# LoRA-adapted layers, then paged-cache attention with rotary embedding and output projection

A Trainium2 kernel in raw Bass, and a series of changes to it. Each change is traced through the code, then its result is given.

Three adapter layers run first for eight batch entries, and their transposed results are stored to `xt_dram`. The main loop then walks 64 units, one per key head and batch entry: the tensor engine projects query, key and value for the next unit while it scores, turns probabilities and sums values for the present one. The main loop's matmul operands are kept as a rounded high part and a low remainder, written by the scalar and vector engines, with gpsimd making some of the low parts, gathering cached rows and splitting weights. The weights stand in two halves of `w_hi` and `w_lo`, refilled chunk by chunk through `w_raw`, while `x_s` and `k_raw` are single buffers. Hand-overs between engines, and most of those between dependent instructions of one engine, go by semaphores, which in the main loop count units, heads or chunks.

## The inputs

The reference program's inputs, by name, type and shape:

~~~text
x: float32 [8, 128, 512]
itok_B_0_23: int32 [8]
itok_B_0_15: int32 [8]
itok_B_3_7: int32 [8]
itok_Bx16_0_63: int32 [8, 16]
itok_B_207_1644: int32 [8]
L0_cond_W: float32 [512, 512]
L0_cond_b: float32 [512]
L0_cond_lora_As: float32 [32, 512, 16]
L0_cond_lora_Bs: float32 [32, 16, 512]
L1_cond_weight: float32 [16, 512, 512]
L2_cond_A: float32 [8, 512, 16]
L2_cond_B: float32 [8, 16, 512]
L3_cond_Wq: float32 [4096, 512]
L3_cond_Wk: float32 [1024, 512]
L3_cond_Wv: float32 [1024, 512]
L3_cond_Wo: float32 [512, 4096]
L3_cond_q_norm_w: float32 [128]
L3_cond_k_norm_w: float32 [128]
L3_cond_k_cache: float32 [64, 32, 8, 128]
L3_cond_v_cache: float32 [64, 32, 8, 128]
~~~

## The kernel

This version passes the check below. Parts that the changes do not touch are left out, as marked.

~~~python
from contextlib import ExitStack
import numpy as np
import concourse.bass as bass
from concourse import mybir
ALU = mybir.AluOpType
ACT = mybir.ActivationFunctionType
F32 = mybir.dt.float32
F32R = mybir.dt.float32r
I32 = mybir.dt.int32
P = 128
B = 8
HID = 512
KT = HID // P
RANK = 16
SLOTS0, SLOTS1, SLOTS2 = 32, 16, 8
HQ, HK, D = 32, 8, 128
GROUP = HQ // HK
PAGES, PSIZE, NPP = 64, 32, 16
CACHE = NPP * PSIZE
CCH = CACHE // P
CH = CCH + 1
KEYS = CACHE + P
ROWS_PER_PAGE = PSIZE // CCH
UNITS = HK * B
WQKV = GROUP * D + 2 * D
WCOLS = KT * WQKV + GROUP * HID
WCH = WCOLS // B
AHEAD = B + 1
THETA = 10000.0
EPS = 1e-06
SCALE = 1.0 / float(np.sqrt(D))
LORA_SCALE = 2.0
NEG = -1e30
TWO_PI = 2.0 * np.pi
TURN_A = 6.28125
TURN_B = float(np.float32(np.round((TWO_PI - TURN_A) * 2.0**21) / 2.0**21))
TURN_C = float(TWO_PI - TURN_A - TURN_B)
ROUND_MAGIC = 1.5 * 2.0**23
PI_BELOW = float(np.nextafter(np.float32(np.pi), np.float32(0.0)))
def build(nc, x, x_t, ids0, ids1, ids2, table, lens, w0_t, bias0, lora_a, lora_b, w1_t, w2_b, w2_a,
          w_qkvo, q_norm, k_norm, k_rows, v_rows, inv_freq, row_in_table, ident_in, out):
    ctx = ExitStack()
    with ctx:
        def sem(name):
            return ctx.enter_context(nc.semaphore(name))
        def sb(name, shape, dt=F32, scope=ctx):
            return scope.enter_context(nc.sbuf_tensor(name, shape, dt))
        def pb(name, shape, scope=ctx):
            return scope.enter_context(nc.psum_tensor(name, shape, F32))
# ... lines 50 to 66 left out
        xt_dram = nc.dram_tensor("xt_split", [B, P, 2, HID], F32).ap()
# ... lines 68 to 72 left out
        def w_home(chunk):
            return ((chunk >> 3) & 1) * WCOLS + (chunk & 7) * WCH
        w_hi_flat = w_hi[:, :, :].rearrange("p s c -> p (s c)")
        w_lo_flat = w_lo[:, :, :].rearrange("p s c -> p (s c)")
        def weight_high(copy, chunk, raw):
            return copy(w_hi_flat[:, bass.ds(w_home(chunk), WCH)], raw)
        def weight_low(chunk, raw):
            hi = w_hi_flat[:, bass.ds(w_home(chunk), WCH)]
            lo = w_lo_flat[:, bass.ds(w_home(chunk), WCH)]
            return nc.gpsimd.tensor_tensor(lo, raw, hi.bitcast(F32), ALU.subtract)
        with ExitStack() as p1:
            def slot(s):
                return s % 2
            def turns_of_slot(i, s):
                return i + s // 2 + 1
# ... lines 88 to 132 left out
            def psem(name):
                return ctx.enter_context(nc.semaphore(name))
# ... lines 135 to 143 left out
            t2_done, t2_out, h2_done, h2_out = (psem(s) for s in ("t2_done", "t2_out", "h2_done", "h2_out"))
            l2_done, x3_out, y_out, t3_done = (psem(s) for s in ("l2_done", "x3_out", "y_out", "t3_done"))
            t3_hi, t3_lo, xt_stored = (psem(s) for s in ("t3_hi", "t3_lo", "xt_stored"))
            tab8_set, pool_step, arg_set, trig_done, tables_set = (
                psem(s) for s in ("tab8_set", "pool_step", "arg_set", "trig_done", "tables_set"))
            w_first_in = [psem(f"w_first_in_{which}") for which in ("even", "odd")]
            def one(t, at):
                return t[bass.ds(at, 1)].rearrange("a p k r -> p (a k) r") if len(t.shape) == 4 else t[bass.ds(at, 1)].rearrange("a p c -> (a p) c")
        with ExitStack() as p2:
            rot_a = sb("rot_a", [P, GROUP + 1, D], scope=p2)
            rot_b = sb("rot_b", [P, GROUP + 1, D], scope=p2)
            rot = sb("rot", [P, GROUP + 1, D], scope=p2)
            key_sum = sb("key_sum", [P, D], scope=p2)
            junk = sb("junk", [P, GROUP + 1, D], scope=p2)
            sq = sb("sq", [P, GROUP + 1], scope=p2)
            var = sb("var", [P, GROUP + 1], scope=p2)
            rstd = sb("rstd", [P, GROUP + 1], scope=p2)
            q_gain = sb("q_gain", [P, GROUP], scope=p2)
            kt_hi = sb("kt_hi", [P, KEYS], F32R, scope=p2)
            kt_lo = sb("kt_lo", [P, KEYS], F32R, scope=p2)
            qt_hi = sb("qt_hi", [P, GROUP * P], F32R, scope=p2)
            qt_lo = sb("qt_lo", [P, GROUP * P], F32R, scope=p2)
            v_hi = sb("v_hi", [P, CH, D], F32R, scope=p2)
            v_lo = sb("v_lo", [P, CH, D], F32R, scope=p2)
            prob = sb("prob", [P, GROUP, KEYS], scope=p2)
            pt_hi = sb("pt_hi", [P, CH, GROUP * P], F32R, scope=p2)
            pt_lo = sb("pt_lo", [P, CH, GROUP * P], F32R, scope=p2)
            ot_hi = sb("ot_hi", [P, GROUP * P], F32R, scope=p2)
            ot_lo = sb("ot_lo", [P, GROUP * P], F32R, scope=p2)
            mask = sb("mask", [P, KEYS], scope=p2)
            low = sb("low", [P, GROUP], scope=p2)
            total = sb("total", [P, GROUP], scope=p2)
            inv = sb("inv", [P, GROUP], scope=p2)
# ... lines 177 to 181 left out
            def psem(name):
                return ctx.enter_context(nc.semaphore(name))
# ... lines 184 to 195 left out
            out_proj, y_added, out_in = psem("out_proj"), psem("y_added"), psem("out_in")
            MIDDLE = KEYS - (512 - P)
            CUTS = ((KEYS - MIDDLE, KEYS), (0, KEYS - MIDDLE)), ((0, MIDDLE), (MIDDLE, KEYS))
            def score_slot(h):
                return P + (h % 2) * KEYS
            with nc.Block() as block:
                @block.sync
                def _(sp):
# ... lines 204 to 246 left out
                    def layers(i, s, input_next=True, weights_next=True, first=False, start=False):
                        if input_next:
                            first_input(i, s + 2)
                        if weights_next:
                            second_weights(i, s + 1, first=start)
                        third_adapter(i, s, first=first)
# ... lines 253 to 258 left out
                    layers(B // 2 - 1, 1, input_next=False, weights_next=False)
                    sp.wait_ge(xt_stored, 16)
                    sp.dma_start(x_s[:, :, :].bitcast(F32), xt_dram[0:1, :, :, :].rearrange("a p s c -> p (a s) c")).then_inc(x_s_in, 16)
                    def step(n, weights, last, finished):
                        if not last:
                            sp.wait_ge(kv_proj, n + 1)
                            sp.nop(nofuse=True)
                            sp.dma_start(x_s[:, :, :].bitcast(F32), xt_dram[bass.ds((n + 1) & 7, 1), :, :, :].rearrange("a p s c -> p (a s) c")).then_inc(x_s_in, 16)
                        if weights:
                            sp.wait_ge(w_split, n + AHEAD)
                            sp.dma_start(w_raw[:, 0, :], w_qkvo[bass.ds(n + AHEAD, 1), :, :].rearrange("a p c -> p (a c)")).then_inc(w_raw_in, 16)
                        if finished:
                            sp.wait_ge(y_added, n)
                            sp.nop(nofuse=True)
                            sp.dma_start(out[bass.ds((n - 1) & 7, 1), :, :].rearrange("a p c -> p (a c)"),
                                         y[:, bass.ds((n - 1) & 7, 1), :].rearrange("p a c -> p (a c)")).then_inc(out_in, 16)
                    sp.wait_ge(xt_stored, 32)
                    step(0, True, False, False)
                    sp.wait_ge(xt_stored, 16 * B)
                    with sp.Fori(1, UNITS - AHEAD) as n:
                        step(n, True, False, False)
                    with sp.Fori(UNITS - AHEAD, UNITS - B + 1) as n:
                        step(n, False, False, False)
# ... lines 282 to 287 left out
                def _(pool):
                    steps = [0]
                    def step(ins):
                        steps[0] += 1
                        ins.then_inc(pool_step, 1)
                        pool.wait_ge(pool_step, steps[0])
                    nc.gpsimd.iota(pos[:, :], [[1, CCH], [CCH, P]], base=0, channel_multiplier=0,
                                   allow_small_or_imprecise_dtypes=True)
# ... lines 296 to 352 left out
                    def gather(row, raw, rows, arrived):
                        pool.nop(nofuse=True)
                        nc.gpsimd.indirect_dma_start(
                            raw[:, :], None, rows, bass.IndirectOffsetOnAxis(row[:, 0:1], axis=0)).then_inc(arrived, 16)
                    def next_rows(u):
                        pool.wait_ge(v_in, 16 * u)
                        pool.wait_ge(k_in, 16 * u)
                        pool.nop(nofuse=True)
                        nc.gpsimd.tensor_copy(row_s[:, :], row_id[:, bass.ds(u, 1)]).then_inc(row_set, 1)
                        pool.wait_ge(row_set, u + 1)
                    def next_keys(u):
                        pool.wait_ge(kc_turned, u)
                        next_rows(u)
                        gather(row_s, k_raw, k_rows, k_in)
                    def sum_queries(u, first=False):
                        pool.wait_ge(q_rotated, u + 1)
                        if not first:
                            pool.wait_ge(rot_turned, u)
                        nc.gpsimd.tensor_tensor(rot[:, 0:GROUP, :], rot_a[:, 0:GROUP, :], rot_b[:, 0:GROUP, :], ALU.add).then_inc(q_summed, 1)
                    def norm_factors(u):
                        pool.wait_ge(var_done, u + 1)
                        nc.gpsimd.tensor_tensor(rstd[:, :], var[:, :], neg_half[:, :], ALU.pow).then_inc(rstd_done, 1)
                    def step(n, weights, keys, last):
                        vl = v_lo[:, 0:CCH, :].rearrange("p c d -> p (c d)")
                        vh = v_hi[:, 0:CCH, :].rearrange("p c d -> p (c d)")
                        pool.wait_ge(v_hi_out, n + 1)
                        nc.gpsimd.tensor_tensor(vl, v_raw[:, :], vh.bitcast(F32), ALU.subtract).then_inc(v_split, 1)
                        if not last:
                            pool.wait_ge(v_split, n + 1)
                            gather(row_s, v_raw, v_rows, v_in)
                        if not last:
                            sum_queries(n + 1)
                            norm_factors(n + 1)
                        if keys:
                            next_keys(n + 2)
                        if weights:
                            pool.wait_ge(w_rounded, n + AHEAD + 1)
                            weight_low(n + AHEAD, w_raw[:, 0, :]).then_inc(w_split, 1)
                    sum_queries(0, first=True)
                    norm_factors(0)
                    next_keys(1)
                    with pool.Fori(0, UNITS - AHEAD) as n:
                        step(n, True, True, False)
                    with pool.Fori(UNITS - AHEAD, UNITS - 2) as n:
                        step(n, False, True, False)
                    step(UNITS - 2, False, False, False)
                    step(UNITS - 1, False, False, True)
                @block.scalar
                def _(act):
                    def copy(dst, src):
                        return nc.scalar.activation(dst, src, ACT.Copy)
                    act.dma_start(ids[:, 0, :], ids0).then_inc(ids_in, 16)
                    def input_high(i, s, first=False):
                        act.wait_ge(xt_in[slot(s)], 16 * turns_of_slot(i, s))
                        if not first:
                            act.wait_ge(base_done, 2 * i + s)
                        copy(xbt_hi[:, :], xbt[:, slot(s), :]).then_inc(xt_hi_out, 1)
                    def lora_high(e, first=False):
                        act.wait_ge(h0_done, e + 1)
# ... lines 412 to 429 left out
                    def third_turned(e, first=False):
                        act.wait_ge(t3_done, e + 1)
                        if not first:
                            act.wait_ge(xt_stored, 16 * e)
                        copy(x3t[:, 0, :], ps_t3[:, :]).then_inc(t3_hi, 1)
# ... lines 435 to 437 left out
                    def layers(i, s, t2=True, t1=True, stored=True, h0_next=True, input_next=True, first=False, second=False):
                        t = 2 * i + s
                        if t2:
                            second_turned(t - 1, first=second)
                        if t1:
                            first_turned(t, first=first)
                        if stored:
                            store(t - 2)
                        if t2:
                            second_low_rank(t - 1, first=second)
                        if h0_next:
                            lora_high(t + 1)
                        if input_next:
                            input_high(i, s + 2)
                        if t2:
                            third_turned(t - 1, first=second)
# ... lines 454 to 470 left out
                    def copy(dst, src):
                        return nc.scalar.activation(dst, src, ACT.Copy)
# ... lines 473 to 480 left out
                    def key_squares(u):
                        act.wait_ge(kv_proj, u + 1)
                        square(ps_kv[:, 0:D], GROUP)
                    def scale_key(u):
                        act.wait_ge(key_summed, u + 1)
                        act.wait_ge(rstd_done, u + 1)
                        nc.scalar.activation(rot[:, GROUP, :], key_sum[:, :], ACT.Copy, scale=rstd[:, GROUP:GROUP + 1]).then_inc(key_scaled, 1)
                    def cached_high(u, first=False):
                        act.wait_ge(kc_turned, u + 1)
                        if not first:
                            act.wait_ge(scores, GROUP * u)
                        copy(kt_hi[:, 0:CACHE], ps_ring[:, 0, :]).then_inc(kc_hi_out, 1)
                    def rotated_high(u):
                        act.wait_ge(rot_turned, u + 1)
                        copy(qt_hi[:, :], ps_q[:, :])
                        copy(kt_hi[:, CACHE:KEYS], ps_kv[:, 2 * D:3 * D]).then_inc(qt_hi_out, 1)
                    def out_high(u):
                        act.wait_ge(pv_done, u + 1)
                        copy(ot_hi[:, :], ps_o[:, :]).then_inc(ot_hi_out, 1)
                    def exps(n, h):
                        act.wait_ge(low_done, GROUP * n + h + 1)
                        nc.scalar.activation(prob[:, h, :], prob[:, h, :], ACT.Exp, bias=low[:, h:h + 1], scale=-1.0,
                                             accum_out=total[:, h:h + 1]).then_inc(exp_done, 1)
                    def normalize(n, h):
                        act.wait_ge(inv_done, GROUP * n + h + 1)
                        nc.scalar.activation(prob[:, h, :], prob[:, h, :], ACT.Copy, scale=inv[:, h:h + 1]).then_inc(prob_done, 1)
                    def chunk_high(n, c, bank):
                        act.wait_ge(p_turned, CH * n + c + 1)
                        copy(pt_hi[:, c, :], ps_ring[:, bank, :]).then_inc(pt_hi_out, 1)
                    def step(n, last, first=False):
                        if not first:
                            out_high(n - 1)
                        exps(n, 0)
                        exps(n, 1)
                        act.wait_ge(kv_proj, n + 1)
                        copy(v_hi[:, CCH, :], ps_kv[:, D:2 * D]).then_inc(vn_hi_out, 1)
                        normalize(n, 0)
                        normalize(n, 1)
                        if not last:
                            cached_high(n + 1)
                        exps(n, 2)
                        exps(n, 3)
                        normalize(n, 2)
                        normalize(n, 3)
                        if not last:
                            query_squares(n + 1, (0, 1))
                        chunk_high(n, 0, 1)
                        chunk_high(n, 1, 0)
                        if not last:
                            query_squares(n + 1, (2, 3))
                            key_squares(n + 1)
                        chunk_high(n, 2, 1)
                        if not last:
                            scale_key(n + 1)
                        chunk_high(n, 3, 0)
                        chunk_high(n, 4, 1)
                        if not last:
                            rotated_high(n + 1)
                    store(B - 2)
                    second_turned(B - 1)
                    query_squares(0, range(GROUP), first=True)
                    key_squares(0)
                    second_low_rank(B - 1)
                    cached_high(0, first=True)
                    scale_key(0)
                    rotated_high(0)
                    third_turned(B - 1)
                    store(B - 1)
                    step(0, False, first=True)
                    with act.Fori(1, UNITS - 1) as n:
                        step(n, False)
                    step(UNITS - 1, True)
                    out_high(UNITS - 1)
                @block.tensor
                def _(pe):
                    def turn(dst, src, done):
                        for k in range(KT):
                            mm = nc.tensor.transpose(dst[:, k * P:(k + 1) * P], src[:, k * P:(k + 1) * P], ident[:, :])
                        mm.then_inc(done, 1)
                    def three(dst, lhs, rhs, first, final):
                        (lh, ll), (rh, rl) = lhs, rhs
                        nc.tensor.matmul(dst, lh, rh, start=first, stop=False)
                        nc.tensor.matmul(dst, lh, rl, start=False, stop=False)
                        return nc.tensor.matmul(dst, ll, rh, start=False, stop=final)
# ... lines 565 to 601 left out
                    def layers(i, s, l0=True, l1=True, l2=True, second=False):
                        t = 2 * i + s
                        if l2:
                            pe.wait_ge(x2_out, t)
                            turn(ps_t2, x2[:, slot(s - 1), :], t2_done)
                        if l1:
                            pe.wait_ge(x1_out, t + 1)
                            turn(ps_t1, x1[:, slot(s), :], t1_done)
                        if l0:
                            base(t + 1)
                        if l2:
                            layer_2_in(i, s - 1)
                        if l0:
                            lora_in(i, s + 1)
                        if l1:
                            layer_1(i, s)
                        if l2:
                            layer_2_out(t - 1, slot(s - 1))
                        if l0:
                            lora_out(t + 1, slot(s + 1))
                        if l2:
                            pe.wait_ge(x3_out, t)
                            if not second:
                                pe.wait_ge(t3_lo, t - 1)
                            turn(ps_t3, x3, t3_done)
# ... lines 627 to 639 left out
                    def weight_rows(unit, at, size):
                        home = ((unit >> 3) & 1) * WCOLS + at
                        return w_hi_flat[:, bass.ds(home, size)], w_lo_flat[:, bass.ds(home, size)]
                    def project(dst, u, at, size, ks=range(KT)):
                        for k in ks:
                            xs = x_s[:, 0, k * P:(k + 1) * P], x_s[:, 1, k * P:(k + 1) * P]
                            mm = three(dst, xs, weight_rows(u, k * WQKV + at, size), k == 0, k == KT - 1)
                        return mm
                    def project_queries(u, first=False):
                        pe.wait_ge(x_s_in, 16 * (u + 1))
                        if not first:
                            pe.wait_ge(w_split, ((u >> 3) << 3) + B)
                            pe.wait_ge(qt_lo_out, u)
                        project(ps_q[:, :], u, 0, GROUP * D, (0, 1))
                    def project_queries_rest(u):
                        project(ps_q[:, :], u, 0, GROUP * D, (2, 3)).then_inc(q_proj, 1)
                    def project_new_key(u, first=False):
                        if not first:
                            pe.wait_ge(vn_lo_out, u)
                        project(ps_kv[:, 0:2 * D], u, GROUP * D, 2 * D, (0,))
                    def project_new_key_rest(u):
                        project(ps_kv[:, 0:2 * D], u, GROUP * D, 2 * D, (1, 2, 3)).then_inc(kv_proj, 1)
                    def turn_cached(u):
                        pe.wait_ge(k_in, 16 * (u + 1))
                        for c in range(CCH):
                            mm = nc.tensor.transpose(ps_ring[:, 0, c * P:(c + 1) * P], k_raw[:, c * D:(c + 1) * D], ident[:, :])
                        mm.then_inc(kc_turned, 1)
                    def turn_rotated(u):
                        pe.wait_ge(q_summed, u + 1)
                        pe.wait_ge(key_scaled, u + 1)
                        for h in range(GROUP):
                            nc.tensor.transpose(ps_q[:, h * P:(h + 1) * P], rot[:, h, :], ident[:, :])
                        nc.tensor.transpose(ps_kv[:, 2 * D:3 * D], rot[:, GROUP, :], ident[:, :]).then_inc(rot_turned, 1)
                    def score_pair(n, pair):
                        pe.wait_ge(low_done, GROUP * n + 2 * pair)
                        heads = 2 * pair, 2 * pair + 1
                        def part(h, piece):
                            lo, hi = CUTS[h % 2][piece]
                            q = qt_hi[:, h * P:(h + 1) * P], qt_lo[:, h * P:(h + 1) * P]
                            return three(ps_s[:, score_slot(h) + lo:score_slot(h) + hi], q,
                                         (kt_hi[:, lo:hi], kt_lo[:, lo:hi]), True, True)
                        for h in heads:
                            part(h, 0)
                        for h in heads:
                            part(h, 1).then_inc(scores, 1)
                    def put_out(u):
                        pe.wait_ge(ot_lo_out, u + 1)
                        for h in range(GROUP):
                            ot = ot_hi[:, h * P:(h + 1) * P], ot_lo[:, h * P:(h + 1) * P]
                            mm = three(ps_o[:, :], ot, weight_rows(u, KT * WQKV + h * HID, HID), h == 0, h == GROUP - 1)
                        mm.then_inc(out_proj, 1)
                    def turn_probs(n, c, bank):
                        for h in range(GROUP):
                            if c == 0:
                                pe.wait_ge(prob_done, GROUP * n + h + 1)
                            mm = nc.tensor.transpose(ps_ring[:, bank, h * P:(h + 1) * P], prob[:, h, c * P:(c + 1) * P], ident[:, :])
                        mm.then_inc(p_turned, 1)
                    def values(n, c):
                        pe.wait_ge(pt_lo_out, CH * n + c + 1)
                        mm = three(ps_o[:, :], (v_hi[:, c, :], v_lo[:, c, :]), (pt_hi[:, c, :], pt_lo[:, c, :]),
                                   c == 0, c == CH - 1)
                        if c == CH - 1:
                            mm.then_inc(pv_done, 1)
                    def step(n, last, first=False):
                        pe.wait_ge(qt_lo_out, n + 1)
                        pe.wait_ge(kc_lo_out, n + 1)
                        score_pair(n, 0)
                        if not last:
                            project_queries(n + 1)
                            turn_cached(n + 1)
                        score_pair(n, 1)
                        if not last:
                            project_queries_rest(n + 1)
                        if not first:
                            put_out(n - 1)
                        if not last:
                            project_new_key(n + 1)
                        turn_probs(n, 0, 1)
                        pe.wait_ge(kc_lo_out, n + 1 if last else n + 2)
                        turn_probs(n, 1, 0)
                        if not last:
                            project_new_key_rest(n + 1)
                        pe.wait_ge(v_split, n + 1)
                        pe.wait_ge(vn_lo_out, n + 1)
                        if not first:
                            pe.wait_ge(y_added, n)
                        pe.wait_ge(pt_lo_out, CH * n + 1)
                        turn_probs(n, 2, 1)
                        values(n, 0)
                        pe.wait_ge(pt_lo_out, CH * n + 2)
                        turn_probs(n, 3, 0)
                        values(n, 1)
                        pe.wait_ge(pt_lo_out, CH * n + 3)
                        turn_probs(n, 4, 1)
                        if not last:
                            turn_rotated(n + 1)
                        values(n, 2)
                        values(n, 3)
                        values(n, 4)
                    pe.wait_ge(w_split, B)
                    project_queries(0, first=True)
                    project_queries_rest(0)
                    project_new_key(0, first=True)
                    project_new_key_rest(0)
                    pe.wait_ge(x2_out, B)
                    turn(ps_t2, x2[:, slot(B - 1), :], t2_done)
                    turn_cached(0)
                    layer_2_in(B // 2 - 1, 1)
                    layer_2_out(B - 1, slot(B - 1))
                    turn_rotated(0)
                    pe.wait_ge(x3_out, B)
                    pe.wait_ge(t3_lo, B - 1)
                    turn(ps_t3, x3, t3_done)
                    step(0, False, first=True)
                    with pe.Fori(1, UNITS - 1) as n:
                        step(n, False)
                    step(UNITS - 1, True)
                    put_out(UNITS - 1)
                @block.vector
                def _(dve):
                    def rest(dst, src, high):
                        return nc.vector.tensor_tensor(dst, src, high.bitcast(F32), ALU.subtract)
                    def input_low(i, s):
                        dve.wait_ge(xt_hi_out, 2 * i + s + 1)
                        rest(xbt_lo[:, :], xbt[:, slot(s), :], xbt_hi[:, :]).then_inc(xt_lo_out, 1)
                    def third_turned(e):
                        dve.wait_ge(t3_hi, e + 1)
                        rest(x3t[:, 1, :], ps_t3[:, :], x3t[:, 0, :]).then_inc(t3_lo, 1)
                    def first_sum(i, s):
                        dve.wait_ge(l0_done, 2 * i + s + 1)
                        dve.wait_ge(x_in[slot(s)], 16 * turns_of_slot(i, s))
                        nc.vector.tensor_tensor(x1[:, slot(s), :], ps_l0[:, :], xb[:, slot(s), :], ALU.add).then_inc(x1_out, 1)
                    def second_sum(e, at):
                        dve.wait_ge(l1_done, e + 1)
                        nc.vector.tensor_tensor(x2[:, at, :], ps_l1[:, :], x1[:, at, :], ALU.add).then_inc(x2_out, 1)
                    def third_sum(e, at, first=False):
                        dve.wait_ge(l2_done, e + 1)
                        if not first:
                            dve.wait_ge(y_out, e)
                        nc.vector.tensor_tensor(x3[:, :], ps_l2[:, :], x2[:, at, :], ALU.add).then_inc(x3_out, 1)
                    def keep_sum(e):
                        dve.wait_ge(x3_out, e + 1)
                        nc.vector.tensor_copy(y[:, bass.ds(e, 1), :].rearrange("p a c -> p (a c)"), x3[:, :]).then_inc(y_out, 1)
                    def rotary_tables(w, signed, cs, sn):
                        half = D // 2
                        def wide(w, cut):
                            return w[:, cut].rearrange("p (b d) -> p b d", b=1).broadcast_to([P, B, half])
                        for here, there in ((slice(0, half), slice(half, D)), (slice(half, D), slice(0, half))):
                            nc.vector.tensor_tensor(cs[:, :, here], cos_t[:, :, :], wide(w, here), ALU.mult)
                            ins = nc.vector.tensor_tensor(sn[:, :, here], sin_t[:, :, :], wide(signed, there), ALU.mult)
                        ins.then_inc(tables_set, 1)
                    def layers(i, s, l0=True, l1=True, l2=True, input_next=True, second=False):
                        t = 2 * i + s
                        if input_next:
                            input_low(i, s + 2)
                        if l1:
                            second_sum(t, slot(s))
                        if l2:
                            dve.wait_ge(x2_out, t)
                            third_sum(t - 1, slot(s - 1), first=second)
                        if l0:
                            dve.wait_ge(x2_out, t)
                            first_sum(i, s + 1)
                        if l2:
                            keep_sum(t - 1)
                        if l2:
                            third_turned(t - 1)
                    nc.vector.memset(h0[:, :], 1.0).then_inc(ones_set, 1)
                    input_low(0, 0)
                    for k in range(KT):
                        dve.wait_ge(w0_hi_out, k + 1)
                        rest(w0_lo[:, k, :], w0_raw[:, k, :], w0_hi[:, k, :]).then_inc(w0_lo_out, 1)
                    first_sum(0, 0)
                    input_low(0, 1)
                    dve.wait_ge(tables_in, 16 * 6)
                    nc.vector.tensor_scalar(tab8[:, :], tab_i[:, :], float(ROWS_PER_PAGE), None, ALU.mult).then_inc(tab8_set, 1)
                    dve.wait_ge(tab8_set, 1)
                    nc.vector.tensor_tensor(
                        row_id[:, :].rearrange("p (g b) -> p g b", g=HK), part_row[:, :].rearrange("p (g b) -> p g b", g=HK),
# ... lines 819 to 824 left out
                    layers(B // 2 - 1, 0, input_next=False)
                    dve.wait_ge(trig_done, 1)
                    rotary_tables(wq_row, wq_signed, cos_q, sin_q)
                    layers(B // 2 - 1, 1, l0=False, input_next=False)
                    def rest(dst, src, high):
                        return nc.vector.tensor_tensor(dst, src, high.bitcast(F32), ALU.subtract)
                    def set_mask(u):
                        nc.vector.tensor_scalar(mask[:, 0:CACHE], pos[:, :], len_f[:, bass.ds(u & 7, 1)], NEG,
                                                ALU.is_ge, ALU.mult).then_inc(mask_set, 1)
                    def swap(src, heads):
                        return src.rearrange("p (h s d) -> p h s d", h=heads, s=2)
# ... lines 836 to 838 left out
                    def rotate_queries(u, first=False):
                        dve.wait_ge(q_proj, u + 1)
                        if not first:
                            dve.wait_ge(q_summed, u)
                        q = ps_q[:, :].rearrange("p (h d) -> p h d", h=GROUP)
                        nc.vector.tensor_tensor(rot_a[:, 0:GROUP, :], q, cos_q[:, bass.ds(u & 7, 1), :].broadcast_to([P, GROUP, D]), ALU.mult)
                    def rotate_queries_rest(u):
                        q = ps_q[:, :].rearrange("p (h d) -> p h d", h=GROUP)
                        for here, there, sines in halves(u, sin_q, GROUP):
                            ins = nc.vector.tensor_tensor(rot_b[:, 0:GROUP, here], q[:, :, there], sines, ALU.mult)
                        ins.then_inc(q_rotated, 1)
                    def variances(u, first=False):
                        dve.wait_ge(sq_done, (GROUP + 1) * (u + 1))
                        if not first:
                            dve.wait_ge(rstd_done, u)
                        nc.vector.tensor_scalar(var[:, :], sq[:, :], 1.0 / D, EPS, ALU.mult, ALU.add).then_inc(var_done, 1)
                    def rotate_key(u, first=False):
                        if not first:
                            dve.wait_ge(key_scaled, u)
                        key = ps_kv[:, 0:D].rearrange("p (h d) -> p h d", h=1)
                        nc.vector.tensor_tensor(rot_a[:, GROUP:, :], key, cos_k[:, bass.ds(u & 7, 1), :], ALU.mult)
                        for here, there, sines in halves(u, sin_k, 1):
                            ins = nc.vector.tensor_tensor(rot_b[:, GROUP:, here], key[:, :, there], sines, ALU.mult)
                        ins.then_inc(key_rotated, 1)
                        dve.wait_ge(key_rotated, u + 1)
                        nc.vector.tensor_tensor(key_sum[:, :], rot_a[:, GROUP, :], rot_b[:, GROUP, :], ALU.add).then_inc(key_summed, 1)
                    def gains(u, first=False):
                        dve.wait_ge(rstd_done, u + 1)
                        nc.vector.tensor_scalar(q_gain[:, :], rstd[:, 0:GROUP], -SCALE, None, ALU.mult).then_inc(gain_done, 1)
                    def values_high(n, first=False):
                        dve.wait_ge(v_in, 16 * (n + 1))
                        if not first:
                            dve.wait_ge(pv_done, n)
                        nc.vector.tensor_copy(v_hi[:, 0:CCH, :].rearrange("p c d -> p (c d)"), v_raw[:, :]).then_inc(v_hi_out, 1)
                    def weights_high(n):
                        dve.wait_ge(w_raw_in, 16 * (n + 1))
                        weight_high(nc.vector.tensor_copy, n + AHEAD, w_raw[:, 0, :]).then_inc(w_rounded, 1)
                    def cached_low(u):
                        dve.wait_ge(kc_hi_out, u + 1)
                        rest(kt_lo[:, 0:CACHE], ps_ring[:, 0, :], kt_hi[:, 0:CACHE]).then_inc(kc_lo_out, 1)
                    def rotated_low(u):
                        dve.wait_ge(qt_hi_out, u + 1)
                        rest(qt_lo[:, :], ps_q[:, :], qt_hi[:, :])
                        rest(kt_lo[:, CACHE:KEYS], ps_kv[:, 2 * D:3 * D], kt_hi[:, CACHE:KEYS]).then_inc(qt_lo_out, 1)
                    def out_low(u):
                        dve.wait_ge(ot_hi_out, u + 1)
                        rest(ot_lo[:, :], ps_o[:, :], ot_hi[:, :]).then_inc(ot_lo_out, 1)
                    def lowest(n, h):
                        dve.wait_ge(scores, GROUP * n + h + 1)
                        dve.nop(nofuse=True)
                        nc.vector.tensor_tensor_reduce(
                            out=prob[:, h, :], in0=ps_s[:, score_slot(h):score_slot(h) + KEYS], in1=mask[:, :], scale=q_gain[:, h:h + 1], scalar=3.0e38,
                            op0=ALU.add, op1=ALU.min, accum_out=low[:, h:h + 1]).then_inc(low_done, 1)
                    def inverse(n, h):
                        dve.wait_ge(exp_done, GROUP * n + h + 1)
                        nc.vector.reciprocal(inv[:, h:h + 1], total[:, h:h + 1]).then_inc(inv_done, 1)
                    def add_out(u):
                        dve.wait_ge(out_proj, u + 1)
                        yb = y[:, bass.ds(u & 7, 1), :].rearrange("p a c -> p (a c)")
                        nc.vector.tensor_tensor(yb, ps_o[:, :], yb, ALU.add).then_inc(y_added, 1)
                    def chunk_low(n, c, bank):
                        dve.wait_ge(pt_hi_out, CH * n + c + 1)
                        rest(pt_lo[:, c, :], ps_ring[:, bank, :], pt_hi[:, c, :]).then_inc(pt_lo_out, 1)
                    def step(n, weights, last, first=False):
                        if not first:
                            out_low(n - 1)
                        dve.wait_ge(mask_set, n + 1)
                        dve.wait_ge(gain_done, n + 1)
                        if not first:
                            dve.wait_ge(p_turned, CH * n)
                        lowest(n, 0)
                        lowest(n, 1)
                        inverse(n, 0)
                        values_high(n, first)
                        inverse(n, 1)
                        dve.wait_ge(vn_hi_out, n + 1)
                        rest(v_lo[:, CCH, :], ps_kv[:, D:2 * D], v_hi[:, CCH, :]).then_inc(vn_lo_out, 1)
                        lowest(n, 2)
                        lowest(n, 3)
                        if not last:
                            cached_low(n + 1)
                        inverse(n, 2)
                        if not last:
                            rotate_queries(n + 1)
                        inverse(n, 3)
                        if not last:
                            rotate_queries_rest(n + 1)
                        if not first:
                            add_out(n - 1)
                        if weights:
                            weights_high(n)
                        chunk_low(n, 0, 1)
                        chunk_low(n, 1, 0)
                        if not last:
                            variances(n + 1)
                            rotate_key(n + 1)
                        chunk_low(n, 2, 1)
                        chunk_low(n, 3, 0)
                        chunk_low(n, 4, 1)
                        if not last:
                            rotated_low(n + 1)
                            gains(n + 1)
                            dve.wait_ge(low_done, GROUP * (n + 1))
                            set_mask(n + 1)
                    dve.wait_ge(tables_set, 1)
                    rotate_queries(0, first=True)
                    rotate_queries_rest(0)
                    rotary_tables(wk_row, wk_signed, cos_k, sin_k)
                    variances(0, first=True)
                    dve.wait_ge(tables_set, 2)
                    rotate_key(0, first=True)
                    dve.wait_ge(x2_out, B)
                    third_sum(B - 1, slot(B - 1))
                    gains(0)
                    cached_low(0)
                    rotated_low(0)
                    keep_sum(B - 1)
                    third_turned(B - 1)
                    nc.vector.memset(mask[:, CACHE:], 0.0)
                    set_mask(0)
                    step(0, True, False, first=True)
                    with dve.Fori(1, UNITS - AHEAD) as n:
                        step(n, True, False)
# ... lines 962 to 966 left out
def kernel(x, itok_B_0_23, itok_B_0_15, itok_B_3_7, itok_Bx16_0_63, itok_B_207_1644, L0_cond_W, L0_cond_b,
# ... lines 968 to 975 left out
    def swap(a):
        return np.swapaxes(np.asarray(a), -1, -2)
# ... lines 978 to 1016 left out
    for name, a in arrays.items():
        a = np.ascontiguousarray(a)
        sent[f"{name}_dram"] = a
        args.append(nc.dram_tensor(f"{name}_dram", a.shape, mybir.dt.from_np(a.dtype), kind="ExternalInput").ap())
    args.append(nc.dram_tensor("out_dram", (B, P, HID), F32, kind="ExternalOutput").ap())
# ... lines 1022 to 1025 left out
~~~

## The check

Each version is built for the chip and then run in the instruction-level simulator with its race detector on. The run must end, and the outputs must be finite and agree with the reference within bounds. A version can fail by a data race (a PSUM bank conflict among them), a semaphore race, a deadlock, NaN or inf, wrong values, a read of memory that it has not written, or a refusal by the build. The simulator fills memory that was never written with NaN and refuses most reads of bytes that still belong to an earlier tile.

## Change 1, to the kernel above

~~~diff
--- before.py
+++ after.py
@@ -144,8 +144,7 @@
             t2_done, t2_out, h2_done, h2_out = (psem(s) for s in ("t2_done", "t2_out", "h2_done", "h2_out"))
             l2_done, x3_out, y_out, t3_done = (psem(s) for s in ("l2_done", "x3_out", "y_out", "t3_done"))
             t3_hi, t3_lo, xt_stored = (psem(s) for s in ("t3_hi", "t3_lo", "xt_stored"))
-            tab8_set, pool_step, arg_set, trig_done, tables_set = (
-                psem(s) for s in ("tab8_set", "pool_step", "arg_set", "trig_done", "tables_set"))
+            tab8_set, pool_step, arg_set, trig_done = (psem(s) for s in ("tab8_set", "pool_step", "arg_set", "trig_done"))
             w_first_in = [psem(f"w_first_in_{which}") for which in ("even", "odd")]
             def one(t, at):
                 return t[bass.ds(at, 1)].rearrange("a p k r -> p (a k) r") if len(t.shape) == 4 else t[bass.ds(at, 1)].rearrange("a p c -> (a p) c")
@@ -272,10 +271,8 @@
                             sp.nop(nofuse=True)
                             sp.dma_start(out[bass.ds((n - 1) & 7, 1), :, :].rearrange("a p c -> p (a c)"),
                                          y[:, bass.ds((n - 1) & 7, 1), :].rearrange("p a c -> p (a c)")).then_inc(out_in, 16)
-                    sp.wait_ge(xt_stored, 32)
-                    step(0, True, False, False)
                     sp.wait_ge(xt_stored, 16 * B)
-                    with sp.Fori(1, UNITS - AHEAD) as n:
+                    with sp.Fori(0, UNITS - AHEAD) as n:
                         step(n, True, False, False)
                     with sp.Fori(UNITS - AHEAD, UNITS - B + 1) as n:
                         step(n, False, False, False)
@@ -372,7 +369,7 @@
                     def norm_factors(u):
                         pool.wait_ge(var_done, u + 1)
                         nc.gpsimd.tensor_tensor(rstd[:, :], var[:, :], neg_half[:, :], ALU.pow).then_inc(rstd_done, 1)
-                    def step(n, weights, keys, last):
+                    def step(n, weights, last, first=False):
                         vl = v_lo[:, 0:CCH, :].rearrange("p c d -> p (c d)")
                         vh = v_hi[:, 0:CCH, :].rearrange("p c d -> p (c d)")
                         pool.wait_ge(v_hi_out, n + 1)
@@ -380,23 +377,23 @@
                         if not last:
                             pool.wait_ge(v_split, n + 1)
                             gather(row_s, v_raw, v_rows, v_in)
-                        if not last:
-                            sum_queries(n + 1)
-                            norm_factors(n + 1)
-                        if keys:
-                            next_keys(n + 2)
                         if weights:
                             pool.wait_ge(w_rounded, n + AHEAD + 1)
                             weight_low(n + AHEAD, w_raw[:, 0, :]).then_inc(w_split, 1)
+                        if not last:
+                            sum_queries(n + 1)
+                            norm_factors(n + 1)
                     sum_queries(0, first=True)
                     norm_factors(0)
                     next_keys(1)
                     with pool.Fori(0, UNITS - AHEAD) as n:
-                        step(n, True, True, False)
+                        step(n, True, False)
+                        next_keys(n + 2)
                     with pool.Fori(UNITS - AHEAD, UNITS - 2) as n:
-                        step(n, False, True, False)
-                    step(UNITS - 2, False, False, False)
-                    step(UNITS - 1, False, False, True)
+                        step(n, False, False)
+                        next_keys(n + 2)
+                    step(UNITS - 2, False, False)
+                    step(UNITS - 1, False, True)
                 @block.scalar
                 def _(act):
                     def copy(dst, src):
@@ -786,8 +783,7 @@
                             return w[:, cut].rearrange("p (b d) -> p b d", b=1).broadcast_to([P, B, half])
                         for here, there in ((slice(0, half), slice(half, D)), (slice(half, D), slice(0, half))):
                             nc.vector.tensor_tensor(cs[:, :, here], cos_t[:, :, :], wide(w, here), ALU.mult)
-                            ins = nc.vector.tensor_tensor(sn[:, :, here], sin_t[:, :, :], wide(signed, there), ALU.mult)
-                        ins.then_inc(tables_set, 1)
+                            nc.vector.tensor_tensor(sn[:, :, here], sin_t[:, :, :], wide(signed, there), ALU.mult)
                     def layers(i, s, l0=True, l1=True, l2=True, input_next=True, second=False):
                         t = 2 * i + s
                         if input_next:
@@ -913,6 +909,8 @@
                         inverse(n, 1)
                         dve.wait_ge(vn_hi_out, n + 1)
                         rest(v_lo[:, CCH, :], ps_kv[:, D:2 * D], v_hi[:, CCH, :]).then_inc(vn_lo_out, 1)
+                        if weights:
+                            weights_high(n)
                         lowest(n, 2)
                         lowest(n, 3)
                         if not last:
@@ -925,8 +923,9 @@
                             rotate_queries_rest(n + 1)
                         if not first:
                             add_out(n - 1)
-                        if weights:
-                            weights_high(n)
+                        if not last:
+                            dve.wait_ge(low_done, GROUP * (n + 1))
+                            set_mask(n + 1)
                         chunk_low(n, 0, 1)
                         chunk_low(n, 1, 0)
                         if not last:
@@ -936,16 +935,12 @@
                         chunk_low(n, 3, 0)
                         chunk_low(n, 4, 1)
                         if not last:
+                            gains(n + 1)
                             rotated_low(n + 1)
-                            gains(n + 1)
-                            dve.wait_ge(low_done, GROUP * (n + 1))
-                            set_mask(n + 1)
-                    dve.wait_ge(tables_set, 1)
                     rotate_queries(0, first=True)
                     rotate_queries_rest(0)
                     rotary_tables(wk_row, wk_signed, cos_k, sin_k)
                     variances(0, first=True)
-                    dve.wait_ge(tables_set, 2)
                     rotate_key(0, first=True)
                     dve.wait_ge(x2_out, B)
                     third_sum(B - 1, slot(B - 1))
~~~

The change deletes tables_set and its two waits, starts the sync loop at unit 0 after all of xt_stored, and moves weights_high, set_mask, gains, weight_low and next_keys within their steps. Two things are to be checked: whether the writes of cos_q and sin_q are complete before rotate_queries(0) reads them, and whether the writes of cos_k and sin_k are complete before rotate_key(0) reads them.

`cos_q` and `sin_q` are written by `rotary_tables(wq_row, wq_signed, cos_q, sin_q)`. Then comes `layers(B // 2 - 1, 1, l0=False, input_next=False)` with t equal to 7: `third_sum(6)` increments `x3_out`, and `keep_sum(6)` stops at `dve.wait_ge(x3_out, e + 1)`, a 7 that needs this seventh sum. The PSUM page of the Trainium skill makes the vector queue strict FIFO, so these tables are complete before `rotate_queries(0, first=True)`.

`cos_k` and `sin_k` are written by four multiplies, and without `ins.then_inc(tables_set, 1)` none of them increments anything. The next vector increment is `var_done` in `variances(0, first=True)`, after that function's only wait. `rotate_key(0, first=True)` skips its `key_scaled` wait, so its first multiply reads `cos_k` with no semaphore reporting the writes.

The Vector engine page of the Trainium skill asks a semaphore for a same-engine read-after-write. It also measured that one intervening op removes the stale read, and `variances` intervenes, so the detector's rule is what breaks: a data race on `cos_k`.

Verdict: it fails with a data race.

Result: the version failed with a data race.

~~~text
RaceCondition: Single-core race (core 0)
READ(cos_k) without proper synchronization with prior op WRITE(cos_k) which is DVE instruction #60, but this READ is only synchronized with DVE instructions through #59.
Prior Instruction I-2191 : DVE TensorTensor out=[dt.float32@cos_k_set:[[1024, 128], [128, 8], [1, 64]]] in=[dt.float32@cos_t_set:[[512, 128], [1, 512]], dt.float32@wk_row_set:[[128, 128], [0, 8], [1, 64]]] op=AluOpType.mult 
Current Instruction I-2197 : DVE TensorTensor out=[dt.float32@rot_a_set+512:[[640, 128], [1, 128]]] in=[dt.float32@ps_kv_set:[[512, 128], [1, 128]], dt.float32@cos_k_set:[[1024, 128], [1, 128]]] op=AluOpType.mult 
~~~

## Change 2, to the kernel above

~~~diff
--- before.py
+++ after.py
@@ -159,8 +159,8 @@
             var = sb("var", [P, GROUP + 1], scope=p2)
             rstd = sb("rstd", [P, GROUP + 1], scope=p2)
             q_gain = sb("q_gain", [P, GROUP], scope=p2)
-            kt_hi = sb("kt_hi", [P, KEYS], F32R, scope=p2)
-            kt_lo = sb("kt_lo", [P, KEYS], F32R, scope=p2)
+            kt_hi = sb("kt_hi", [P, 2 * KEYS], F32R, scope=p2)
+            kt_lo = sb("kt_lo", [P, 2 * KEYS], F32R, scope=p2)
             qt_hi = sb("qt_hi", [P, GROUP * P], F32R, scope=p2)
             qt_lo = sb("qt_lo", [P, GROUP * P], F32R, scope=p2)
             v_hi = sb("v_hi", [P, CH, D], F32R, scope=p2)
@@ -196,6 +196,8 @@
             out_proj, y_added, out_in = psem("out_proj"), psem("y_added"), psem("out_in")
             MIDDLE = KEYS - (512 - P)
             CUTS = ((KEYS - MIDDLE, KEYS), (0, KEYS - MIDDLE)), ((0, MIDDLE), (MIDDLE, KEYS))
+            def keys_of(kt, u, lo, hi):
+                return kt[:, bass.ds((u & 1) * KEYS + lo, hi - lo)]
             def score_slot(h):
                 return P + (h % 2) * KEYS
             with nc.Block() as block:
@@ -380,6 +382,8 @@
                         if not last:
                             pool.wait_ge(v_split, n + 1)
                             gather(row_s, v_raw, v_rows, v_in)
+                        if keys:
+                            next_keys(n + 2)
                         if not last:
                             sum_queries(n + 1)
                             norm_factors(n + 1)
@@ -510,14 +514,14 @@
                     def step(n, last, first=False):
                         if not first:
                             out_high(n - 1)
+                        if not last:
+                            cached_high(n + 1, first=first)
                         exps(n, 0)
                         exps(n, 1)
                         act.wait_ge(kv_proj, n + 1)
                         copy(v_hi[:, CCH, :], ps_kv[:, D:2 * D]).then_inc(vn_hi_out, 1)
                         normalize(n, 0)
                         normalize(n, 1)
-                        if not last:
-                            cached_high(n + 1)
                         exps(n, 2)
                         exps(n, 3)
                         normalize(n, 2)
@@ -656,11 +660,11 @@
                     def project_new_key(u, first=False):
                         if not first:
                             pe.wait_ge(vn_lo_out, u)
-                        project(ps_kv[:, 0:2 * D], u, GROUP * D, 2 * D, (0,))
-                    def project_new_key_rest(u):
-                        project(ps_kv[:, 0:2 * D], u, GROUP * D, 2 * D, (1, 2, 3)).then_inc(kv_proj, 1)
-                    def turn_cached(u):
+                        project(ps_kv[:, 0:2 * D], u, GROUP * D, 2 * D).then_inc(kv_proj, 1)
+                    def turn_cached(u, second=False):
                         pe.wait_ge(k_in, 16 * (u + 1))
+                        if second:
+                            pe.wait_ge(kc_lo_out, 1)
                         for c in range(CCH):
                             mm = nc.tensor.transpose(ps_ring[:, 0, c * P:(c + 1) * P], k_raw[:, c * D:(c + 1) * D], ident[:, :])
                         mm.then_inc(kc_turned, 1)
@@ -677,7 +681,7 @@
                             lo, hi = CUTS[h % 2][piece]
                             q = qt_hi[:, h * P:(h + 1) * P], qt_lo[:, h * P:(h + 1) * P]
                             return three(ps_s[:, score_slot(h) + lo:score_slot(h) + hi], q,
-                                         (kt_hi[:, lo:hi], kt_lo[:, lo:hi]), True, True)
+                                         (keys_of(kt_hi, n, lo, hi), keys_of(kt_lo, n, lo, hi)), True, True)
                         for h in heads:
                             part(h, 0)
                         for h in heads:
@@ -701,24 +705,23 @@
                         if c == CH - 1:
                             mm.then_inc(pv_done, 1)
                     def step(n, last, first=False):
+                        if not last:
+                            turn_cached(n + 1, second=first)
                         pe.wait_ge(qt_lo_out, n + 1)
                         pe.wait_ge(kc_lo_out, n + 1)
                         score_pair(n, 0)
                         if not last:
                             project_queries(n + 1)
-                            turn_cached(n + 1)
                         score_pair(n, 1)
                         if not last:
                             project_queries_rest(n + 1)
                         if not first:
                             put_out(n - 1)
-                        if not last:
-                            project_new_key(n + 1)
                         turn_probs(n, 0, 1)
                         pe.wait_ge(kc_lo_out, n + 1 if last else n + 2)
                         turn_probs(n, 1, 0)
                         if not last:
-                            project_new_key_rest(n + 1)
+                            project_new_key(n + 1)
                         pe.wait_ge(v_split, n + 1)
                         pe.wait_ge(vn_lo_out, n + 1)
                         if not first:
@@ -740,7 +743,6 @@
                     project_queries(0, first=True)
                     project_queries_rest(0)
                     project_new_key(0, first=True)
-                    project_new_key_rest(0)
                     pe.wait_ge(x2_out, B)
                     turn(ps_t2, x2[:, slot(B - 1), :], t2_done)
                     turn_cached(0)
@@ -875,11 +877,11 @@
                         weight_high(nc.vector.tensor_copy, n + AHEAD, w_raw[:, 0, :]).then_inc(w_rounded, 1)
                     def cached_low(u):
                         dve.wait_ge(kc_hi_out, u + 1)
-                        rest(kt_lo[:, 0:CACHE], ps_ring[:, 0, :], kt_hi[:, 0:CACHE]).then_inc(kc_lo_out, 1)
+                        rest(keys_of(kt_lo, u, 0, CACHE), ps_ring[:, 0, :], keys_of(kt_hi, u, 0, CACHE)).then_inc(kc_lo_out, 1)
                     def rotated_low(u):
                         dve.wait_ge(qt_hi_out, u + 1)
                         rest(qt_lo[:, :], ps_q[:, :], qt_hi[:, :])
-                        rest(kt_lo[:, CACHE:KEYS], ps_kv[:, 2 * D:3 * D], kt_hi[:, CACHE:KEYS]).then_inc(qt_lo_out, 1)
+                        rest(keys_of(kt_lo, u, CACHE, KEYS), ps_kv[:, 2 * D:3 * D], keys_of(kt_hi, u, CACHE, KEYS)).then_inc(qt_lo_out, 1)
                     def out_low(u):
                         dve.wait_ge(ot_hi_out, u + 1)
                         rest(ot_lo[:, :], ps_o[:, :], ot_hi[:, :]).then_inc(ot_lo_out, 1)
@@ -954,6 +956,7 @@
                     rotated_low(0)
                     keep_sum(B - 1)
                     third_turned(B - 1)
+                    dve.wait_ge(y_out, B)
                     nc.vector.memset(mask[:, CACHE:], 0.0)
                     set_mask(0)
                     step(0, True, False, first=True)
~~~

The change doubles kt_hi and kt_lo, adds keys_of to select a half by unit parity, merges project_new_key, moves cached_high and turn_cached earlier, and adds a next_keys call and a y_out wait. Two things are to be checked: whether cached_high and rotated_high write the half of kt_hi that keys_of selects, and whether next_keys runs once per unit, as row_set and k_in count.

`keys_of` adds `(u & 1) * KEYS`, which is 0 for even units and 640 for odd ones. `cached_high` still has `copy(kt_hi[:, 0:CACHE], ps_ring[:, 0, :])` and `rotated_high` still writes `kt_hi[:, CACHE:KEYS]`, so unit 1 also goes to half 0. In `step(0, False, first=True)` the tensor engine issues `turn_cached(1)`, raising `kc_turned` to 2, and then `score_pair(0, 0)`, whose first piece reads columns 384 to 640 of half 0. The scalar engine calls `cached_high(n + 1, first=first)` with `first` True, so the `scores` wait is skipped and `kc_turned` at 2 releases it. It writes columns 0 to 512 while those later matmuls may still read 384 to 512. That is a data race on `kt_hi`.

`next_keys(n + 2)` now stands before `sum_queries(n + 1)` and again after `norm_factors(n + 1)`, so `row_set` and `k_in` advance twice per unit. This second fault comes later: gpsimd's step 0 waits for `values_high(0)`, which follows `inverse(0, 0)` and hence `exps(0, 0)`, issued behind `cached_high(1)`.

Verdict: it fails with a data race.

Result: the version failed with a data race.

~~~text
RaceCondition: Single-core race (core 0)
WRITE(kt_hi) without proper synchronization with prior op READ(kt_hi) which is PE instruction #344, but this WRITE is only synchronized with PE instructions through #341.
Prior Instruction I-1576 :  PE Matmult out=[dt.float32@ps_s_set+512:[[1536, 128], [1, 256]]] in=[dt.float32r@kt_hi_set+384:[[1280, 128], [1, 256]], dt.float32r@qt_lo_set:[[512, 128], [1, 128]]] start_tensor_calc=False stop_tensor_calc=True tile_size=(128, 128) tile_position=(0, 0) 
Current Instruction I-1029 : ACT Activation wait:S[kc_turned]>=2 out=[dt.float32r@kt_hi_set:[[1280, 128], [1, 512]]] in=[dt.float32@ps_ring_set:[[1024, 128], [1, 512]], 0, 1, 0] func=ActivationFunctionType.Copy  update:S[kc_hi_out]++1
~~~

## Change 3, to the kernel above

~~~diff
--- before.py
+++ after.py
@@ -272,10 +272,8 @@
                             sp.nop(nofuse=True)
                             sp.dma_start(out[bass.ds((n - 1) & 7, 1), :, :].rearrange("a p c -> p (a c)"),
                                          y[:, bass.ds((n - 1) & 7, 1), :].rearrange("p a c -> p (a c)")).then_inc(out_in, 16)
-                    sp.wait_ge(xt_stored, 32)
-                    step(0, True, False, False)
                     sp.wait_ge(xt_stored, 16 * B)
-                    with sp.Fori(1, UNITS - AHEAD) as n:
+                    with sp.Fori(0, UNITS - AHEAD) as n:
                         step(n, True, False, False)
                     with sp.Fori(UNITS - AHEAD, UNITS - B + 1) as n:
                         step(n, False, False, False)
@@ -372,7 +370,7 @@
                     def norm_factors(u):
                         pool.wait_ge(var_done, u + 1)
                         nc.gpsimd.tensor_tensor(rstd[:, :], var[:, :], neg_half[:, :], ALU.pow).then_inc(rstd_done, 1)
-                    def step(n, weights, keys, last):
+                    def step(n, weights, last, first=False):
                         vl = v_lo[:, 0:CCH, :].rearrange("p c d -> p (c d)")
                         vh = v_hi[:, 0:CCH, :].rearrange("p c d -> p (c d)")
                         pool.wait_ge(v_hi_out, n + 1)
@@ -380,23 +378,23 @@
                         if not last:
                             pool.wait_ge(v_split, n + 1)
                             gather(row_s, v_raw, v_rows, v_in)
-                        if not last:
-                            sum_queries(n + 1)
-                            norm_factors(n + 1)
-                        if keys:
-                            next_keys(n + 2)
                         if weights:
                             pool.wait_ge(w_rounded, n + AHEAD + 1)
                             weight_low(n + AHEAD, w_raw[:, 0, :]).then_inc(w_split, 1)
+                        if not last:
+                            sum_queries(n + 1)
+                            norm_factors(n + 1)
                     sum_queries(0, first=True)
                     norm_factors(0)
                     next_keys(1)
                     with pool.Fori(0, UNITS - AHEAD) as n:
-                        step(n, True, True, False)
+                        step(n, True, False)
+                        next_keys(n + 2)
                     with pool.Fori(UNITS - AHEAD, UNITS - 2) as n:
-                        step(n, False, True, False)
-                    step(UNITS - 2, False, False, False)
-                    step(UNITS - 1, False, False, True)
+                        step(n, False, False)
+                        next_keys(n + 2)
+                    step(UNITS - 2, False, False)
+                    step(UNITS - 1, False, True)
                 @block.scalar
                 def _(act):
                     def copy(dst, src):
@@ -913,6 +911,8 @@
                         inverse(n, 1)
                         dve.wait_ge(vn_hi_out, n + 1)
                         rest(v_lo[:, CCH, :], ps_kv[:, D:2 * D], v_hi[:, CCH, :]).then_inc(vn_lo_out, 1)
+                        if weights:
+                            weights_high(n)
                         lowest(n, 2)
                         lowest(n, 3)
                         if not last:
@@ -925,8 +925,9 @@
                             rotate_queries_rest(n + 1)
                         if not first:
                             add_out(n - 1)
-                        if weights:
-                            weights_high(n)
+                        if not last:
+                            dve.wait_ge(low_done, GROUP * (n + 1))
+                            set_mask(n + 1)
                         chunk_low(n, 0, 1)
                         chunk_low(n, 1, 0)
                         if not last:
@@ -936,10 +937,8 @@
                         chunk_low(n, 3, 0)
                         chunk_low(n, 4, 1)
                         if not last:
+                            gains(n + 1)
                             rotated_low(n + 1)
-                            gains(n + 1)
-                            dve.wait_ge(low_done, GROUP * (n + 1))
-                            set_mask(n + 1)
                     dve.wait_ge(tables_set, 1)
                     rotate_queries(0, first=True)
                     rotate_queries_rest(0)
~~~

The change starts the sync loop at unit 0 after all of xt_stored, and moves weights_high, set_mask and gains earlier on the vector engine and weight_low before sum_queries on gpsimd. Two things are to be checked: whether the waits on w_raw_in, w_rounded and w_split can all be met in the new order, and whether weights_high overwrites only w_hi columns that no pending matmul reads.

Sync's `step` fills `w_raw` after `kv_proj` n + 1 and `w_split` n + 9. `weights_high(n)` waits for `w_raw_in` 16(n + 1), and `weight_low` for `w_rounded` n + 10. Past unit 0, `kv_proj` n + 1 comes from the tensor engine's step n − 1, and `w_split` n + 9 from gpsimd's step n − 1, which needs `values_high(n - 1)` and `weights_high(n - 1)` of vector step n − 1. Unit 0's thresholds are unchanged, and `store(B - 1)` precedes the scalar engine's `step(0, False, first=True)`. No wait depends on a line behind the moved one, so no circle forms. `set_mask(n + 1)` takes its `low_done` wait along, and `gains(n + 1)` now stands behind that wait too, so neither overwrites a `mask` or `q_gain` that a `lowest` of unit n still reads.

Chunk n + 9 takes 640 columns in the half opposite to the one unit n + 1 projects from. `put_out(n - 1)` shares the half only for n % 8 of 7 or 0; the chunk then covers columns 0 to 640 or 640 to 1280, and `put_out` reads 3072 to 5120. At n = 7 unit 7's projections are over, since `vn_hi_out` 8 follows `kv_proj` 8. Columns past 3072 of that half are first refilled at n = 11, after `add_out(7)` waited for `out_proj` 8.

Verdict: it passes the check.

Result: the version passed the check.

## Change 4, to the kernel above

~~~diff
--- before.py
+++ after.py
@@ -159,8 +159,8 @@
             var = sb("var", [P, GROUP + 1], scope=p2)
             rstd = sb("rstd", [P, GROUP + 1], scope=p2)
             q_gain = sb("q_gain", [P, GROUP], scope=p2)
-            kt_hi = sb("kt_hi", [P, KEYS], F32R, scope=p2)
-            kt_lo = sb("kt_lo", [P, KEYS], F32R, scope=p2)
+            kt_hi = sb("kt_hi", [P, 2 * KEYS], F32R, scope=p2)
+            kt_lo = sb("kt_lo", [P, 2 * KEYS], F32R, scope=p2)
             qt_hi = sb("qt_hi", [P, GROUP * P], F32R, scope=p2)
             qt_lo = sb("qt_lo", [P, GROUP * P], F32R, scope=p2)
             v_hi = sb("v_hi", [P, CH, D], F32R, scope=p2)
@@ -196,6 +196,8 @@
             out_proj, y_added, out_in = psem("out_proj"), psem("y_added"), psem("out_in")
             MIDDLE = KEYS - (512 - P)
             CUTS = ((KEYS - MIDDLE, KEYS), (0, KEYS - MIDDLE)), ((0, MIDDLE), (MIDDLE, KEYS))
+            def keys_of(kt, u, lo, hi):
+                return kt[:, bass.ds((u & 1) * KEYS + lo, hi - lo)]
             def score_slot(h):
                 return P + (h % 2) * KEYS
             with nc.Block() as block:
@@ -380,11 +382,11 @@
                         if not last:
                             pool.wait_ge(v_split, n + 1)
                             gather(row_s, v_raw, v_rows, v_in)
+                        if keys:
+                            next_keys(n + 2)
                         if not last:
                             sum_queries(n + 1)
                             norm_factors(n + 1)
-                        if keys:
-                            next_keys(n + 2)
                         if weights:
                             pool.wait_ge(w_rounded, n + AHEAD + 1)
                             weight_low(n + AHEAD, w_raw[:, 0, :]).then_inc(w_split, 1)
@@ -488,12 +490,12 @@
                     def cached_high(u, first=False):
                         act.wait_ge(kc_turned, u + 1)
                         if not first:
-                            act.wait_ge(scores, GROUP * u)
-                        copy(kt_hi[:, 0:CACHE], ps_ring[:, 0, :]).then_inc(kc_hi_out, 1)
+                            act.wait_ge(scores, GROUP * (u - 1))
+                        copy(keys_of(kt_hi, u, 0, CACHE), ps_ring[:, 0, :]).then_inc(kc_hi_out, 1)
                     def rotated_high(u):
                         act.wait_ge(rot_turned, u + 1)
                         copy(qt_hi[:, :], ps_q[:, :])
-                        copy(kt_hi[:, CACHE:KEYS], ps_kv[:, 2 * D:3 * D]).then_inc(qt_hi_out, 1)
+                        copy(keys_of(kt_hi, u, CACHE, KEYS), ps_kv[:, 2 * D:3 * D]).then_inc(qt_hi_out, 1)
                     def out_high(u):
                         act.wait_ge(pv_done, u + 1)
                         copy(ot_hi[:, :], ps_o[:, :]).then_inc(ot_hi_out, 1)
@@ -510,14 +512,14 @@
                     def step(n, last, first=False):
                         if not first:
                             out_high(n - 1)
+                        if not last:
+                            cached_high(n + 1, first=first)
                         exps(n, 0)
                         exps(n, 1)
                         act.wait_ge(kv_proj, n + 1)
                         copy(v_hi[:, CCH, :], ps_kv[:, D:2 * D]).then_inc(vn_hi_out, 1)
                         normalize(n, 0)
                         normalize(n, 1)
-                        if not last:
-                            cached_high(n + 1)
                         exps(n, 2)
                         exps(n, 3)
                         normalize(n, 2)
@@ -656,11 +658,11 @@
                     def project_new_key(u, first=False):
                         if not first:
                             pe.wait_ge(vn_lo_out, u)
-                        project(ps_kv[:, 0:2 * D], u, GROUP * D, 2 * D, (0,))
-                    def project_new_key_rest(u):
-                        project(ps_kv[:, 0:2 * D], u, GROUP * D, 2 * D, (1, 2, 3)).then_inc(kv_proj, 1)
-                    def turn_cached(u):
+                        project(ps_kv[:, 0:2 * D], u, GROUP * D, 2 * D).then_inc(kv_proj, 1)
+                    def turn_cached(u, second=False):
                         pe.wait_ge(k_in, 16 * (u + 1))
+                        if second:
+                            pe.wait_ge(kc_lo_out, 1)
                         for c in range(CCH):
                             mm = nc.tensor.transpose(ps_ring[:, 0, c * P:(c + 1) * P], k_raw[:, c * D:(c + 1) * D], ident[:, :])
                         mm.then_inc(kc_turned, 1)
@@ -718,7 +720,7 @@
                         pe.wait_ge(kc_lo_out, n + 1 if last else n + 2)
                         turn_probs(n, 1, 0)
                         if not last:
-                            project_new_key_rest(n + 1)
+                            project_new_key(n + 1)
                         pe.wait_ge(v_split, n + 1)
                         pe.wait_ge(vn_lo_out, n + 1)
                         if not first:
@@ -740,7 +742,6 @@
                     project_queries(0, first=True)
                     project_queries_rest(0)
                     project_new_key(0, first=True)
-                    project_new_key_rest(0)
                     pe.wait_ge(x2_out, B)
                     turn(ps_t2, x2[:, slot(B - 1), :], t2_done)
                     turn_cached(0)
@@ -875,11 +876,11 @@
                         weight_high(nc.vector.tensor_copy, n + AHEAD, w_raw[:, 0, :]).then_inc(w_rounded, 1)
                     def cached_low(u):
                         dve.wait_ge(kc_hi_out, u + 1)
-                        rest(kt_lo[:, 0:CACHE], ps_ring[:, 0, :], kt_hi[:, 0:CACHE]).then_inc(kc_lo_out, 1)
+                        rest(keys_of(kt_lo, u, 0, CACHE), ps_ring[:, 0, :], keys_of(kt_hi, u, 0, CACHE)).then_inc(kc_lo_out, 1)
                     def rotated_low(u):
                         dve.wait_ge(qt_hi_out, u + 1)
                         rest(qt_lo[:, :], ps_q[:, :], qt_hi[:, :])
-                        rest(kt_lo[:, CACHE:KEYS], ps_kv[:, 2 * D:3 * D], kt_hi[:, CACHE:KEYS]).then_inc(qt_lo_out, 1)
+                        rest(keys_of(kt_lo, u, CACHE, KEYS), ps_kv[:, 2 * D:3 * D], keys_of(kt_hi, u, CACHE, KEYS)).then_inc(qt_lo_out, 1)
                     def out_low(u):
                         dve.wait_ge(ot_hi_out, u + 1)
                         rest(ot_lo[:, :], ps_o[:, :], ot_hi[:, :]).then_inc(ot_lo_out, 1)
@@ -954,6 +955,7 @@
                     rotated_low(0)
                     keep_sum(B - 1)
                     third_turned(B - 1)
+                    dve.wait_ge(y_out, B)
                     nc.vector.memset(mask[:, CACHE:], 0.0)
                     set_mask(0)
                     step(0, True, False, first=True)
~~~

The change doubles kt_hi and kt_lo, adds keys_of to select a half by unit parity, moves cached_high and next_keys earlier, folds project_new_key_rest into project_new_key, and adds a y_out wait. Two things are to be checked: whether project_new_key runs once per unit, as readers of kv_proj and ps_kv assume, and whether score_pair reads the half of kt_hi and kt_lo written for its unit.

In the tensor engine's `step`, `project_new_key(n + 1)` still stands after `put_out(n - 1)`, and the former `project_new_key_rest(n + 1)` line now calls it again. Each call runs all four k and ends in `.then_inc(kv_proj, 1)`. The prologue makes `kv_proj` 1, so sync's step 0 loads unit 1 into `x_s`, taking `x_s_in` to 32. In step 0 the first call makes `kv_proj` 2. Sync's step 1 accepts that as the last read of unit 1 and starts the copy of unit 2 into the same single `x_s`. The second call then reads `x_s`, with only the `x_s_in` 32 of `project_queries(1)` behind it; the `turn_probs` calls and `kc_lo_out` wait between the calls say nothing of that copy. This is a data race on `x_s`, and a chip could mix two batch entries in `ps_kv`.

`score_pair` still reads `(kt_hi[:, lo:hi], kt_lo[:, lo:hi])`, columns 0 to 640, while unit 1's keys are written to 640 to 1280. Unit 1 would be scored on unit 0's keys, but only in step 1, behind the racing call of step 0.

Verdict: it fails with a data race.

Result: the version failed with a data race.

~~~text
RaceCondition: Single-core race (core 0)
READ(x_s) without proper synchronization with prior op WRITE(x_s) that updates x_s_in to 48, but this READ only waited on x_s_in >= 32. The prior op is SDMA packets on HWDGE queue of SP (qSPDynamicHW) engines 0,1,2,3,4,5,6,7,8,9,10,11,12,13,14,15 (#68 on engine 0).
Prior Instruction I-452 :  SP DMACopy out=[dt.float32@x_s_set:[[1024, 128], [1, 1024]], R64[SP_bcreg0_lo:SP_bcreg0_hi]] in=[dt.float32@xt_split_set:R[SP_tmp_450][[1024, 128], [1, 1024]], R64[SP_bcreg0_lo:SP_bcreg0_hi]] queue=qSPDynamicHW mode=Copy oob_is_err=True cce_op=AluOpType.bypass single_packet=False ant_dge_precooked=True  update:S[x_s_in]+=16
[cut]
~~~

## Change 5, on top of change 3

~~~diff
--- before.py
+++ after.py
@@ -939,7 +939,6 @@
                         if not last:
                             gains(n + 1)
                             rotated_low(n + 1)
-                    dve.wait_ge(tables_set, 1)
                     rotate_queries(0, first=True)
                     rotate_queries_rest(0)
                     rotary_tables(wk_row, wk_signed, cos_k, sin_k)
~~~

The change removes the vector engine's wait for tables_set to reach 1 ahead of rotate_queries(0), and keeps both increments and the later wait for 2. Two things are to be checked: whether another wait on the vector engine ensures that cos_q and sin_q are written before rotate_queries(0) and rotate_queries_rest(0) read them, and whether the remaining tables_set wait covers cos_k and sin_k before rotate_key(0).

After `rotary_tables(wq_row, wq_signed, cos_q, sin_q)` the vector program issues `layers(B // 2 - 1, 1, l0=False, input_next=False)`, where t is 7. `third_sum(6)` gives `x3_out` its seventh increment, one for each index 0 to 6, and `keep_sum(6)` stops at `dve.wait_ge(x3_out, e + 1)`, which is 7. The four table multiplies stand ahead of `third_sum(6)`, and the PSUM page of the Trainium skill makes the vector queue strict FIFO. When that wait passes, `cos_q` and `sin_q` are written. `rotate_queries(0, first=True)`, which reads `cos_q`, and `rotate_queries_rest(0)`, which is given `sin_q`, are both issued behind it.

`rotary_tables` increments `tables_set` once per call, on its last `sn` multiply. The `wq_row` call makes it 1 and the `wk_row` call makes it 2. `dve.wait_ge(tables_set, 2)` remains between `variances(0, first=True)` and `rotate_key(0, first=True)`, so it needs the last multiply of the second call. The other three writes of `cos_k` and `sin_k` precede that one in the same queue, so `rotate_key(0)` reads finished tables.

Verdict: it passes the check.

Result: the version passed the check.
